# A change to a kernel

A Trainium2 kernel in raw Bass for eight cores. Each change is traced through the code before it is run; then its result is given, and at the end why.

## The inputs

From the reference program:

~~~python
kernel_name = 'mk_conv_preact_d1_conv_nchw128_79d41f'
_drawn_inputs = setup_inputs
def setup_inputs(seed: int = 0):
    np.random.seed(seed)
    _w = jnp.asarray
    def _rec_inputs():
        import jax
        import jax.numpy as jnp
        _gk = jax.random.key(seed)
        x = -8.268e-05 + 0.9999 * jax.random.normal(jax.random.fold_in(_gk, 1), (8, 128, 224, 224), jnp.float32)
        return x
    x = _rec_inputs()
    def _L0_conv_setup():
        import jax, jax.numpy as jnp
        import numpy as np
        WS = 7
        NUM_HEADS = 4
        key = jax.random.key(seed)
        k1, k2, k3 = jax.random.split(key, 3)
        B, C, H, W = (8, 128, 224, 224)
        x = jax.random.normal(k1, (B, C, H, W), dtype=jnp.float32)
        w_qkv = jax.random.normal(k2, (3 * C, C), dtype=jnp.float32) * C ** (-0.5)
        w_proj = jax.random.normal(k3, (C, C), dtype=jnp.float32) * C ** (-0.5)
        return {'x': x, 'w_qkv': w_qkv, 'w_proj': w_proj}
    _L0_conv_all = _L0_conv_setup()
    _L0_conv_in = {k: v for k, v in _L0_conv_all.items() if k in ('w_qkv', 'w_proj', )}
    del _L0_conv_all
    return {
        "x": x,
        "L0_conv_w_qkv": _L0_conv_in["w_qkv"],
        "L0_conv_w_proj": _L0_conv_in["w_proj"],
    }
def setup_inputs(seed=0):
    import zlib
    import numpy as np
    out = dict(_drawn_inputs(seed))
    spreads = {}
    factors = {}
    for name, (base, spread) in spreads.items():
        noise = np.random.default_rng([zlib.crc32(name.encode()), seed]).standard_normal(out[name].shape)
        drawn = base * np.exp(spread * noise) if base else spread * noise
        out[name] = jnp.asarray(drawn.astype(out[name].dtype))
    for name, factor in factors.items():
        out[name] = (out[name] * factor).astype(out[name].dtype)
    return out
~~~

## The kernel

This version passes the check below.

~~~python
import concourse.bass as bass
from concourse import mybir
from contextlib import ExitStack
FP32 = mybir.dt.float32
FP32R = mybir.dt.float32r
ALU = mybir.AluOpType
ACT = mybir.ActivationFunctionType
AX = mybir.AxisListType
WS = 7
N = WS * WS
NH = 4
GROUPS = 32
EPS = 1e-5
def window_attention_groupnorm_kernel(nc, x, w_qkv_t, w_proj_t, group_mean, out):
    P, PIXELS = x.shape
    C = P
    HD = C // NH
    SCALE = HD ** -0.5
    OCT = 8
    TOK = OCT * N
    UNIT = 2 * OCT
    UTOK = UNIT * N
    NUNIT = PIXELS // UTOK
    PAIRS = UNIT // 2
    PN = PAIRS * N
    HALF = P // 2
    UPS = 2
    STRIP = UPS * UTOK
    STRIPS = PIXELS // STRIP
    SLOTS = STRIPS // 2
    PIECES = STRIP // TOK
    COUNTS = PIXELS // TOK
    SLACK = HALF - N + 1
    BANK = 512
    RING = 2
    EXPS = 4
    assert NUNIT * UTOK == PIXELS and STRIPS * STRIP == PIXELS and STRIPS == 2 * SLOTS
    WARM_COUNT, WARM_MEAN, WARM_COEF = 24, 10, 4
    DEV, SPREAD, GROUP_STEPS = 1, 2, 4
    COEF_STEPS = 2
    ctx = ExitStack()
    with ctx:
        def sb(name, shape, dtype=FP32):
            return ctx.enter_context(nc.sbuf_tensor(name, shape, dtype))
        def pb(name, shape):
            return ctx.enter_context(nc.psum_tensor(name, shape, FP32))
        def sem(name):
            return ctx.enter_context(nc.semaphore(name))
        w_qkv = sb("w_qkv", [P, 3 * C])
        w_proj = sb("w_proj", [P, C])
        w_high = sb("w_high", [P, 2, C], FP32R)
        w_low = sb("w_low", [P, 2, C], FP32R)
        bias = sb("bias", [P, 2])
        group = sb("group", [P, P])
        bn = sb("bn", [P, COUNTS, 6])
        mv = sb("mv", [P, 2])
        minus_mean = sb("minus_mean", [P, 1])
        dev = sb("dev", [P, 1])
        spread = sb("spread", [P, 1])
        gvar = sb("gvar", [P, 1])
        minus_half = sb("minus_half", [P, 1])
        coef = sb("coef", [P, 2])
        pixels = sb("pixels", [P, SLOTS, STRIP])
        xn = sb("xn", [P, 2, UNIT, HALF])
        xn_high = sb("xn_high", [P, 2, UTOK], FP32R)
        xn_low = sb("xn_low", [P, 2, UTOK], FP32R)
        keys = sb("keys", [P, 2, UTOK + SLACK])
        queries = sb("queries", [P, 2, UTOK])
        values = sb("values", [P, RING, PAIRS, C])
        expd = sb("expd", [P, EXPS, NH, PN])
        att = sb("att", [P, RING, NH, PN])
        smax = sb("smax", [P, PN])
        half = sb("half", [P, 2, PN])
        den = sb("den", [P, 2, PN])
        rden = sb("rden", [P, 2, PN])
        att_out = sb("att_out", [P, 2, PAIRS, 2, N])
        ps_s = pb("ps_scores", [P, NH, BANK])
        ps_o = pb("ps_out", [P, 2, BANK])
        ps_even = pb("ps_even", [P, BANK])
        ps_odd = pb("ps_odd", [P, BANK])
        GCOL = BANK - 1
        s_w = sem("weights_loaded")
        s_pad = sem("pads_set")
        s_x = [sem(f"strip_loaded{i}") for i in range(SLOTS)]
        s_piece = [sem(f"last_counted_octet_loaded{i}") for i in range(PIECES)]
        s_st = [sem(f"strip_stored{i}") for i in range(SLOTS)]
        s_bn = sem("strip_counted")
        s_mv = sem("channel_stats_ready")
        s_gm = sem("group_mean_in_psum")
        s_c = sem("group_steps_done")
        s_gv = sem("group_var_in_psum")
        s_cp = sem("coef_steps_done")
        s_wh = sem("weights_high_ready")
        s_wl = sem("weights_low_ready")
        s_bias_ps = sem("bias_in_psum")
        s_bias = sem("bias_copied")
        s_xh = sem("unit_high_ready")
        s_k_ps = sem("octet_k_in_psum")
        s_q_ps = sem("octet_q_in_psum")
        s_v_ps = sem("octet_v_in_psum")
        s_s = sem("scores_in_psum")
        s_max = sem("max_ready")
        s_sub = sem("max_subtracted")
        s_e = sem("exp_ready")
        s_half = sem("half_sums_ready")
        s_den = sem("denominator_ready")
        s_r = sem("reciprocal_ready")
        s_o_ps = sem("attended_in_psum")
        s_p = sem("projected")
        s_low = sem("unit_low_ready")
        s_xn = sem("unit_normalised")
        s_even = sem("even_bank_copied")
        s_odd = sem("odd_bank_copied")
        s_free = sem("scores_used")
        s_att = sem("attention_ready")
        s_o = sem("attended_copied")
        s_res = sem("residual_added")
        def need(eng, semaphore, value):
            if value > 0:
                eng.wait_ge(semaphore, value)
        def plain(ap):
            return ap.bitcast(FP32)
        def octet_pixels(g):
            return pixels[:, g // PIECES % SLOTS, g % PIECES * TOK:(g % PIECES + 1) * TOK]
        def unit_pixels(u):
            return pixels[:, u // UPS % SLOTS, u % UPS * UTOK:(u % UPS + 1) * UTOK]
        def by_window(ap):
            return ap.rearrange("p (w n) -> p w n", n=N)
        def unit_tokens(u):
            return xn[:, u % 2, :, 0:N]
        counted = list(range(SLOTS, STRIPS)) + list(range(SLOTS))
        def loads_before(s):
            return (2 if s < SLOTS else 3) - (s % SLOTS == counted[-1])
        def steps(stages):
            offsets = [offset for _, offset in stages]
            for t in range(-max(offsets), NUNIT - min(offsets)):
                for stage, offset in stages:
                    if 0 <= t + offset < NUNIT:
                        stage(t + offset)
        block = ctx.enter_context(nc.Block())
        @block.sync
        def _(sp):
            def load(s):
                sp.dma_start(pixels[:, s % SLOTS, :],
                             x[:, s * STRIP:(s + 1) * STRIP]).then_inc(s_x[s % SLOTS], 16)
            for n, s in enumerate(counted[:-1]):
                need(sp, s_bn, n - SLOTS + 1)
                load(s)
                if n == 1:
                    sp.dma_start(w_qkv[:, :], w_qkv_t).then_inc(s_w, 16)
                    sp.dma_start(w_proj[:, :], w_proj_t).then_inc(s_w, 16)
                    sp.dma_start(group[:, :], group_mean).then_inc(s_w, 16)
            sp.wait_ge(s_bn, SLOTS)
            for o in range(PIECES):
                g = counted[-1] * PIECES + o
                sp.dma_start(octet_pixels(g), x[:, g * TOK:(g + 1) * TOK]).then_inc(s_piece[o], 16)
            for s in range(STRIPS - 1):
                sp.wait_ge(s_o_ps, (s + 1) * UPS + 1)
                sp.dma_start(out[:, s * STRIP:(s + 1) * STRIP],
                             pixels[:, s % SLOTS, :]).then_inc(s_st[s % SLOTS], 16)
                if 0 < s <= SLOTS:
                    sp.wait_ge(s_st[s - 1], 16)
                    load(s - 1 + SLOTS)
            for u in range(NUNIT - UPS, NUNIT):
                sp.wait_ge(s_o_ps, min(u + 2, NUNIT))
                if u == NUNIT - 1:
                    sp.wait_ge(s_res, 1)
                sp.dma_start(out[:, u * UTOK:(u + 1) * UTOK],
                             unit_pixels(u)).then_inc(s_st[SLOTS - 1], 16)
            for slot in range(SLOTS):
                sp.wait_ge(s_st[slot], 16 * (1 + (UPS if slot == SLOTS - 1 else 1)))
        @block.gpsimd
        def _(pool):
            pool.memset(xn[:, :, :, N:], 0.0).then_inc(s_pad, 1)
            pool.memset(keys[:, :, UTOK:], 0.0).then_inc(s_pad, 1)
            pool.memset(minus_half[:, :], -0.5).then_inc(s_pad, 1)
            pool.wait_ge(s_pad, 3)
            def low_part(u):
                pool.wait_ge(s_xh, u + 1)
                pool.tensor_tensor(xn_low[:, u % RING, :], unit_pixels(u), plain(xn_high[:, u % RING, :]),
                                   ALU.subtract).then_inc(s_low, 1)
            for u in range(RING):
                low_part(u)
            pool.wait_ge(s_c, GROUP_STEPS)
            pool.tensor_tensor(coef[:, 0:1], gvar[:, :], minus_half[:, :], ALU.pow).then_inc(s_cp, 1)
            pool.wait_ge(s_cp, 1)
            pool.tensor_tensor(coef[:, 1:2], minus_mean[:, :], coef[:, 0:1],
                               ALU.mult).then_inc(s_cp, 1)
            def sum_halves(u):
                a = expd[:, u % EXPS, :, :]
                pool.wait_ge(s_e, u + 1)
                need(pool, s_den, u)
                pool.tensor_tensor(half[:, :, :], a[:, 0:2, :], a[:, 2:4, :],
                                   ALU.add).then_inc(s_half, 1)
            def normalise_attention(u):
                pool.wait_ge(s_r, u + 1)
                need(pool, s_o_ps, u - RING + 1)
                pool.tensor_tensor(att[:, u % RING, :, :], expd[:, u % EXPS, :, :],
                                   rden[:, u % 2, :].unsqueeze(1).broadcast_to([P, NH, PN]),
                                   ALU.mult).then_inc(s_att, 1)
            def next_low_part(u):
                if u >= RING:
                    low_part(u)
            steps([(next_low_part, 3), (normalise_attention, -2), (sum_halves, 0)])
        @block.scalar
        def _(act):
            def loaded(u):
                s = u // UPS
                act.wait_ge(s_x[s % SLOTS], 16 * loads_before(s))
            def high_part(u):
                loaded(u)
                need(act, s_q_ps, 2 * (u - RING + 1))
                act.activation(xn_high[:, u % RING, :], unit_pixels(u), ACT.Copy).then_inc(s_xh, 1)
            for u in range(RING):
                high_part(u)
            act.wait_ge(s_w, 48)
            act.wait_ge(s_cp, 1)
            act.activation(w_high[:, :, :].rearrange("p a c -> p (a c)"), w_qkv[:, 0:2 * C],
                           ACT.Copy, scale=coef[:, 0:1]).then_inc(s_wh, 1)
            act.wait_ge(s_cp, COEF_STEPS)
            act.wait_ge(s_bias, 1)
            def next_high_part(u):
                if u >= RING:
                    high_part(u)
            def normalise(u):
                loaded(u)
                need(act, s_v_ps, 2 * (u - RING + 1))
                act.activation(unit_tokens(u), by_window(unit_pixels(u)), ACT.Identity,
                               scale=coef[:, 0:1], bias=coef[:, 1:2]).then_inc(s_xn, 1)
            def copy_q(u, o, ps, copied):
                act.wait_ge(s_q_ps, 2 * u + o + 1)
                need(act, s_s, u - RING + 1)
                act.activation(queries[:, u % RING, o * TOK:(o + 1) * TOK], ps[:, 0:TOK],
                               ACT.Identity, bias=bias[:, 0:1]).then_inc(copied, 1)
            def copy_k(u, o, ps, copied):
                act.wait_ge(s_k_ps, 2 * u + o + 1)
                need(act, s_s, u - RING + 1)
                act.activation(keys[:, u % RING, o * TOK:(o + 1) * TOK], ps[:, 0:TOK],
                               ACT.Identity, bias=bias[:, 1:2]).then_inc(copied, 1)
            def copy_v(u, o, ps, copied):
                act.wait_ge(s_v_ps, 2 * u + o + 1)
                need(act, s_o_ps, u - RING + 1)
                act.activation(values[:, u % RING, o * PAIRS // 2:(o + 1) * PAIRS // 2, :],
                               ps[:, :].rearrange("p (a c) -> p a c", c=C),
                               ACT.Copy).then_inc(copied, 1)
            def copy_first_k(u):
                copy_k(u, 0, ps_odd, s_odd)
            def copy_first_q(u):
                copy_q(u, 0, ps_even, s_even)
            def copy_second_q(u):
                copy_q(u, 1, ps_odd, s_odd)
            def copy_first_v(u):
                copy_v(u, 0, ps_even, s_even)
            def copy_second_v(u):
                copy_v(u, 1, ps_odd, s_odd)
            def copy_second_k(u):
                copy_k(u, 1, ps_even, s_even)
            def exp(u):
                a = expd[:, u % EXPS, :, :]
                act.wait_ge(s_sub, u + 1)
                act.activation(a, a, ACT.Exp, scale=-SCALE).then_inc(s_e, 1)
            def copy_attended(u):
                act.wait_ge(s_o_ps, u + 1)
                need(act, s_p, u - 1)
                act.activation(att_out[:, u % 2, :, :, :].rearrange("p a j n -> p j a n"),
                               ps_o[:, :, 0:PN].rearrange("p j (a n) -> p j a n", n=N),
                               ACT.Copy).then_inc(s_o, 1)
            steps([(copy_second_k, 0), (copy_second_v, -4), (exp, -2), (copy_attended, -5),
                   (copy_second_q, 0), (next_high_part, 2), (copy_first_v, -3), (copy_first_k, 1),
                   (copy_first_q, 1), (normalise, -2)])
        @block.tensor
        def _(pe):
            def keep_warm(matmuls):
                for _ in range(matmuls):
                    pe.matmul(ps_odd[:, 0:TOK], xn_high[:, 0, 0:C], xn_high[:, 0, 0:TOK],
                              start=True, stop=True)
            pe.wait_ge(s_xh, 1)
            pe.wait_ge(s_bn, STRIPS - 4)
            keep_warm(WARM_COUNT)
            pe.wait_ge(s_bn, STRIPS)
            keep_warm(WARM_MEAN)
            pe.wait_ge(s_w, 48)
            pe.wait_ge(s_mv, 1)
            pe.matmul(ps_o[:, 0, GCOL:GCOL + 1], group[:, :], mv[:, 0:1], start=True,
                      stop=True).then_inc(s_gm, 1)
            pe.wait_ge(s_c, SPREAD)
            pe.matmul(ps_o[:, 0, GCOL:GCOL + 1], group[:, :], spread[:, :], start=True,
                      stop=True).then_inc(s_gv, 1)
            pe.wait_ge(s_pad, 3)
            keep_warm(WARM_COEF)
            pe.wait_ge(s_cp, COEF_STEPS)
            for w in range(2):
                mm = pe.matmul(ps_o[:, 1, GCOL - w:GCOL - w + 1], w_qkv[:, w * C:(w + 1) * C],
                               coef[:, 1:2], start=True, stop=True)
            mm.then_inc(s_bias_ps, 1)
            pe.wait_ge(s_wl, 1)
            def three_passes(ps, w, u, o):
                high = xn_high[:, u % RING, o * TOK:(o + 1) * TOK]
                low = xn_low[:, u % RING, o * TOK:(o + 1) * TOK]
                pe.matmul(ps[:, 0:TOK], w_high[:, w, :], high, start=True, stop=False)
                pe.matmul(ps[:, 0:TOK], w_high[:, w, :], low, start=False, stop=False)
                return pe.matmul(ps[:, 0:TOK], w_low[:, w, :], high, start=False, stop=True)
            def project_v(u, o, ps):
                for a in range(PAIRS // 2):
                    w = o * OCT + 2 * a
                    mm = pe.matmul(ps[:, a * C:(a + 1) * C],
                                   xn[:, u % 2, w:w + 2, :].rearrange("p j n -> p (j n)"),
                                   w_qkv[:, 2 * C:3 * C], start=True, stop=True)
                return mm
            def first_k(u):
                pe.wait_ge(s_low, 1).then_inc(s_low, -1)
                if u > 0:
                    pe.wait_ge(s_odd, 1).then_inc(s_odd, -1)
                three_passes(ps_odd, 1, u, 0).then_inc(s_k_ps, 1)
            def first_q(u):
                if u > 0:
                    pe.wait_ge(s_even, 1).then_inc(s_even, -1)
                three_passes(ps_even, 0, u, 0).then_inc(s_q_ps, 1)
            def second_k(u):
                pe.wait_ge(s_even, 1).then_inc(s_even, -1)
                three_passes(ps_even, 1, u, 1).then_inc(s_k_ps, 1)
            def second_q(u):
                pe.wait_ge(s_odd, 1).then_inc(s_odd, -1)
                three_passes(ps_odd, 0, u, 1).then_inc(s_q_ps, 1)
            def first_v(u):
                pe.wait_ge(s_xn, 1).then_inc(s_xn, -1)
                pe.wait_ge(s_even, 1).then_inc(s_even, -1)
                project_v(u, 0, ps_even).then_inc(s_v_ps, 1)
            def second_v(u):
                pe.wait_ge(s_odd, 1).then_inc(s_odd, -1)
                project_v(u, 1, ps_odd).then_inc(s_v_ps, 1)
            def scores(u):
                if u > 0:
                    pe.wait_ge(s_free, 1).then_inc(s_free, -1)
                for a in range(PAIRS):
                    for j in range(2):
                        t = (2 * a + j) * N
                        for h in range(NH):
                            rows = slice(h * HD, (h + 1) * HD)
                            mm = pe.matmul(ps_s[j * HALF:(j + 1) * HALF, h, a * N:(a + 1) * N],
                                           keys[rows, u % RING, t:t + HALF],
                                           queries[rows, u % RING, t:t + N], start=True, stop=True)
                mm.then_inc(s_s, 1)
            def attend(u):
                if u == NUNIT - 1:
                    pe.wait_ge(s_even, 1).then_inc(s_even, -1)
                    pe.wait_ge(s_odd, 1).then_inc(s_odd, -1)
                pe.wait_ge(s_att, 1).then_inc(s_att, -1)
                if u > 0:
                    pe.wait_ge(s_res, 1).then_inc(s_res, -1)
                for a in range(PAIRS):
                    for j in range(2):
                        rows = slice(j * HALF, j * HALF + N)
                        for h in range(NH):
                            mm = pe.matmul(ps_o[h * HD:(h + 1) * HD, j, a * N:(a + 1) * N],
                                           values[rows, u % RING, a, h * HD:(h + 1) * HD],
                                           att[rows, u % RING, h, a * N:(a + 1) * N],
                                           start=True, stop=True)
                mm.then_inc(s_o_ps, 1)
            def project(u):
                pe.wait_ge(s_o, 1).then_inc(s_o, -1)
                tokens = att_out[:, u % RING, :, :, :].rearrange("p a j n -> p (a j n)")
                for o in range(2):
                    mm = pe.matmul(ps_o[:, o, 0:TOK], w_proj[:, :],
                                   tokens[:, o * TOK:(o + 1) * TOK], start=True, stop=True)
                mm.then_inc(s_p, 1)
            def step(t):
                for stage, offset in ((project, -5), (first_q, 1), (second_v, -3), (second_k, 1),
                                      (scores, 0), (attend, -4), (second_q, 1), (first_v, -2),
                                      (first_k, 2)):
                    if 0 <= t + offset < NUNIT:
                        stage(t + offset)
            FULL = 5
            TURNS = (NUNIT - 2 - FULL) // 2
            for t in range(-2, FULL):
                step(t)
            with pe.Fori(0, TURNS):
                step(FULL)
                step(FULL + 1)
            for t in range(FULL + 2 * TURNS, NUNIT + 5):
                step(t)
        @block.vector
        def _(dve):
            dve.wait_ge(s_pad, 3)
            for n, s in enumerate(counted):
                if n < STRIPS - 1:
                    dve.wait_ge(s_x[s % SLOTS], 16 * (n // SLOTS + 1))
                for o in range(PIECES):
                    if n == STRIPS - 1:
                        dve.wait_ge(s_piece[o], 16)
                    ins = dve.bn_stats(bn[:, n * PIECES + o, :], octet_pixels(s * PIECES + o))
                ins.then_inc(s_bn, 1)
            dve.wait_ge(s_bn, STRIPS)
            dve.bn_aggr(mv[:, :], bn[:, :, :].rearrange("p a t -> p (a t)")).then_inc(s_mv, 1)
            dve.wait_ge(s_mv, 1)
            dve.wait_ge(s_gm, 1)
            dve.tensor_tensor(dev[:, :], mv[:, 0:1], ps_o[:, 0, GCOL:GCOL + 1],
                              ALU.subtract).then_inc(s_c, 1)
            dve.wait_ge(s_c, DEV)
            dve.scalar_tensor_tensor(spread[:, :], dev[:, :], dev[:, :], mv[:, 1:2], ALU.mult,
                                     ALU.add).then_inc(s_c, 1)
            dve.tensor_tensor(minus_mean[:, :], dev[:, :], mv[:, 0:1], ALU.subtract).then_inc(s_c, 1)
            dve.wait_ge(s_gv, 1)
            dve.tensor_scalar(gvar[:, :], ps_o[:, 0, GCOL:GCOL + 1], EPS, None, ALU.add).then_inc(s_c, 1)
            dve.wait_ge(s_wh, 1)
            dve.scalar_tensor_tensor(w_low[:, :, :].rearrange("p a c -> p (a c)"), w_qkv[:, 0:2 * C],
                                     coef[:, 0:1], plain(w_high[:, :, :]).rearrange("p a c -> p (a c)"),
                                     ALU.mult, ALU.subtract).then_inc(s_wl, 1)
            dve.wait_ge(s_bias_ps, 1)
            dve.tensor_scalar(bias[:, 0:1], ps_o[:, 1, GCOL:GCOL + 1], 1.0, None, ALU.mult)
            dve.tensor_scalar(bias[:, 1:2], ps_o[:, 1, GCOL - 1:GCOL], 1.0, None,
                              ALU.mult).then_inc(s_bias, 1)
            def max_of_heads(u):
                dve.wait_ge(s_s, u + 1)
                need(dve, s_sub, u)
                dve.tensor_reduce(smax[:, :], ps_s[:, :, 0:PN].rearrange("p h n -> p n h"), AX.X,
                                  ALU.max).then_inc(s_max, 1)
            def subtract_max(u):
                dve.wait_ge(s_max, u + 1)
                need(dve, s_half, u - EXPS + 3)
                dve.tensor_tensor(expd[:, u % EXPS, :, :],
                                  smax[:, :].unsqueeze(1).broadcast_to([P, NH, PN]),
                                  ps_s[:, :, 0:PN], ALU.subtract).then_inc(s_sub, 1)
                if u < NUNIT - 1:
                    dve.wait_ge(s_sub, u + 1).then_inc(s_free, 1)
            def sum_heads(u):
                dve.wait_ge(s_half, u + 1)
                dve.tensor_tensor(den[:, u % 2, :], half[:, 0, :], half[:, 1, :],
                                  ALU.add).then_inc(s_den, 1)
            def reciprocal(u):
                dve.wait_ge(s_den, u + 1)
                dve.reciprocal(rden[:, u % 2, :], den[:, u % 2, :]).then_inc(s_r, 1)
            def add_residual(u):
                dve.wait_ge(s_p, u + 1)
                px = unit_pixels(u).rearrange("p (o t) -> p o t", o=2)
                dve.tensor_tensor(px, ps_o[:, :, 0:TOK], px, ALU.add).then_inc(s_res, 1)
            steps([(add_residual, -5), (reciprocal, -2), (max_of_heads, 0), (subtract_max, 0), (sum_heads, -1)])
def kernel(x, L0_conv_w_qkv, L0_conv_w_proj):
    import numpy as np
    import concourse.bacc as bacc
    from concourse.bass_utils import run_bass_kernel_spmd
    x = np.asarray(x)
    B, C, H, W = x.shape
    windows = x.reshape(B, C, H // WS, WS, W // WS, WS).transpose(0, 1, 2, 4, 3, 5)
    windows = np.ascontiguousarray(windows).reshape(B, C, H * W)
    size = C // GROUPS
    shared = {
        "w_qkv_t": np.ascontiguousarray(np.asarray(L0_conv_w_qkv).T),
        "w_proj_t": np.ascontiguousarray(np.asarray(L0_conv_w_proj).T),
        "group_mean": np.kron(np.eye(GROUPS, dtype=np.float32),
                              np.full((size, size), 1.0 / size, np.float32)),
    }
    maps = [{"x": windows[b], **shared} for b in range(B)]
    nc = bacc.Bacc("TRN2", target_bir_lowering=False, num_devices=B)
    args = [nc.dram_tensor(n, a.shape, FP32, kind="ExternalInput").ap() for n, a in maps[0].items()]
    out = nc.dram_tensor("out", windows.shape[1:], FP32, kind="ExternalOutput").ap()
    window_attention_groupnorm_kernel(nc, *args, out)
    r = run_bass_kernel_spmd(nc, maps, core_ids=list(range(B)))
    y = np.stack([r.results[b]["out"] for b in range(B)])
    y = y.reshape(B, C, H // WS, W // WS, WS, WS).transpose(0, 1, 2, 4, 3, 5)
    return np.ascontiguousarray(y).reshape(B, C, H, W)
~~~

## The check

Each version is built for the chip and then run in the instruction-level simulator with its race detector on. The run must end, and the outputs must be finite and agree with the reference within bounds. A version can fail by a data race, a semaphore race, a deadlock, NaN or inf, wrong values, a read of memory that it has not written, or a refusal by the build. The simulator fills memory that was never written with NaN and refuses most reads of bytes that still belong to an earlier tile.

## Change 1, to the kernel above

~~~diff
--- before.py
+++ after.py
@@ -34,10 +34,14 @@
     BANK = 512
     RING = 2
     EXPS = 4
+    VALS = 3
+    EVEN = OCT * (N + 1)
     assert NUNIT * UTOK == PIXELS and STRIPS * STRIP == PIXELS and STRIPS == 2 * SLOTS
-    WARM_COUNT, WARM_MEAN, WARM_COEF = 24, 10, 4
-    DEV, SPREAD, GROUP_STEPS = 1, 2, 4
-    COEF_STEPS = 2
+    EARLY = 26
+    EARLY_SHARE, LATE_SHARE = EARLY / STRIPS, (STRIPS - EARLY) / STRIPS
+    WARM_COUNT, WARM_MEAN, WARM_COEF = 10, 3, 2
+    EARLY_STEPS, LATE_STEPS = 2, 4
+    DEV, SPREAD, MINUS_MEAN, GROUP_STEPS = 3, 4, 5, 6
     ctx = ExitStack()
     with ctx:
         def sb(name, shape, dtype=FP32):
@@ -48,30 +52,36 @@
             return ctx.enter_context(nc.semaphore(name))
         w_qkv = sb("w_qkv", [P, 3 * C])
         w_proj = sb("w_proj", [P, C])
-        w_high = sb("w_high", [P, 2, C], FP32R)
-        w_low = sb("w_low", [P, 2, C], FP32R)
-        bias = sb("bias", [P, 2])
-        group = sb("group", [P, P])
-        bn = sb("bn", [P, COUNTS, 6])
+        w_high = sb("w_high", [P, 3, C], FP32R)
+        w_low = sb("w_low", [P, 3, C], FP32R)
+        mv_early = sb("mv_early", [P, 2])
+        mv_share = sb("mv_share", [P, 2])
+        mv_late = sb("mv_late", [P, 2])
         mv = sb("mv", [P, 2])
+        apart = sb("apart", [P, 1])
+        between = sb("between", [P, 1])
+        var = sb("var", [P, 1])
         minus_mean = sb("minus_mean", [P, 1])
         dev = sb("dev", [P, 1])
         spread = sb("spread", [P, 1])
         gvar = sb("gvar", [P, 1])
         minus_half = sb("minus_half", [P, 1])
-        coef = sb("coef", [P, 2])
+        coef = sb("coef", [P, 1])
         pixels = sb("pixels", [P, SLOTS, STRIP])
-        xn = sb("xn", [P, 2, UNIT, HALF])
-        xn_high = sb("xn_high", [P, 2, UTOK], FP32R)
-        xn_low = sb("xn_low", [P, 2, UTOK], FP32R)
+        xn_high = sb("xn_high", [P, RING, UNIT, HALF], FP32R)
+        xn_low = sb("xn_low", [P, RING, UNIT, HALF], FP32R)
+        centred = sb("centred", [P, UTOK])
         keys = sb("keys", [P, 2, UTOK + SLACK])
         queries = sb("queries", [P, 2, UTOK])
+        values_made = sb("values_made", [P, VALS, PAIRS, C])
         values = sb("values", [P, RING, PAIRS, C])
         expd = sb("expd", [P, EXPS, NH, PN])
+        bn = expd[:, EXPS - 1, 0:2, :].rearrange("p h n -> p (h n)")[:, 0:6 * COUNTS]
+        group = expd[:, EXPS - 1, 2, 0:P]
         att = sb("att", [P, RING, NH, PN])
         smax = sb("smax", [P, PN])
         half = sb("half", [P, 2, PN])
-        den = sb("den", [P, 2, PN])
+        den = sb("den", [P, PN])
         rden = sb("rden", [P, 2, PN])
         att_out = sb("att_out", [P, 2, PAIRS, 2, N])
         ps_s = pb("ps_scores", [P, NH, BANK])
@@ -85,15 +95,15 @@
         s_piece = [sem(f"last_counted_octet_loaded{i}") for i in range(PIECES)]
         s_st = [sem(f"strip_stored{i}") for i in range(SLOTS)]
         s_bn = sem("strip_counted")
+        s_early = sem("early_stats_steps_done")
         s_mv = sem("channel_stats_ready")
         s_gm = sem("group_mean_in_psum")
         s_c = sem("group_steps_done")
         s_gv = sem("group_var_in_psum")
-        s_cp = sem("coef_steps_done")
+        s_cp = sem("coef_ready")
         s_wh = sem("weights_high_ready")
         s_wl = sem("weights_low_ready")
-        s_bias_ps = sem("bias_in_psum")
-        s_bias = sem("bias_copied")
+        s_xc = sem("unit_centred")
         s_xh = sem("unit_high_ready")
         s_k_ps = sem("octet_k_in_psum")
         s_q_ps = sem("octet_q_in_psum")
@@ -107,8 +117,9 @@
         s_r = sem("reciprocal_ready")
         s_o_ps = sem("attended_in_psum")
         s_p = sem("projected")
+        s_val = [sem(f"values_moved{i}") for i in range(RING)]
+        s_last_v = sem("last_values_copied")
         s_low = sem("unit_low_ready")
-        s_xn = sem("unit_normalised")
         s_even = sem("even_bank_copied")
         s_odd = sem("odd_bank_copied")
         s_free = sem("scores_used")
@@ -120,14 +131,14 @@
                 eng.wait_ge(semaphore, value)
         def plain(ap):
             return ap.bitcast(FP32)
+        def unit_part(split, u):
+            return split[:, u % RING, :, 0:N]
         def octet_pixels(g):
             return pixels[:, g // PIECES % SLOTS, g % PIECES * TOK:(g % PIECES + 1) * TOK]
         def unit_pixels(u):
             return pixels[:, u // UPS % SLOTS, u % UPS * UTOK:(u % UPS + 1) * UTOK]
         def by_window(ap):
             return ap.rearrange("p (w n) -> p w n", n=N)
-        def unit_tokens(u):
-            return xn[:, u % 2, :, 0:N]
         counted = list(range(SLOTS, STRIPS)) + list(range(SLOTS))
         def loads_before(s):
             return (2 if s < SLOTS else 3) - (s % SLOTS == counted[-1])
@@ -149,7 +160,7 @@
                 if n == 1:
                     sp.dma_start(w_qkv[:, :], w_qkv_t).then_inc(s_w, 16)
                     sp.dma_start(w_proj[:, :], w_proj_t).then_inc(s_w, 16)
-                    sp.dma_start(group[:, :], group_mean).then_inc(s_w, 16)
+                    sp.dma_start(group, group_mean).then_inc(s_w, 16)
             sp.wait_ge(s_bn, SLOTS)
             for o in range(PIECES):
                 g = counted[-1] * PIECES + o
@@ -171,21 +182,23 @@
                 sp.wait_ge(s_st[slot], 16 * (1 + (UPS if slot == SLOTS - 1 else 1)))
         @block.gpsimd
         def _(pool):
-            pool.memset(xn[:, :, :, N:], 0.0).then_inc(s_pad, 1)
+            pool.memset(plain(xn_high[:, :, :, N:]), 0.0).then_inc(s_pad, 1)
+            pool.memset(plain(xn_low[:, :, :, N:]), 0.0).then_inc(s_pad, 1)
             pool.memset(keys[:, :, UTOK:], 0.0).then_inc(s_pad, 1)
             pool.memset(minus_half[:, :], -0.5).then_inc(s_pad, 1)
-            pool.wait_ge(s_pad, 3)
+            pool.wait_ge(s_pad, 4)
+            pool.wait_ge(s_c, GROUP_STEPS)
+            pool.tensor_tensor(coef[:, :], gvar[:, :], minus_half[:, :], ALU.pow).then_inc(s_cp, 1)
+            def values_moved(u):
+                if u >= 0:
+                    pool.wait_ge(s_val[u % RING], 16 * (u // RING + 1))
             def low_part(u):
-                pool.wait_ge(s_xh, u + 1)
-                pool.tensor_tensor(xn_low[:, u % RING, :], unit_pixels(u), plain(xn_high[:, u % RING, :]),
-                                   ALU.subtract).then_inc(s_low, 1)
-            for u in range(RING):
-                low_part(u)
-            pool.wait_ge(s_c, GROUP_STEPS)
-            pool.tensor_tensor(coef[:, 0:1], gvar[:, :], minus_half[:, :], ALU.pow).then_inc(s_cp, 1)
-            pool.wait_ge(s_cp, 1)
-            pool.tensor_tensor(coef[:, 1:2], minus_mean[:, :], coef[:, 0:1],
-                               ALU.mult).then_inc(s_cp, 1)
+                if u > 0:
+                    pool.wait_ge(s_xc, u)
+                    pool.wait_ge(s_xh, u + 1)
+                    values_moved(u - 4)
+                    pool.tensor_tensor(unit_part(xn_low, u), by_window(centred[:, :]),
+                                       plain(unit_part(xn_high, u)), ALU.subtract).then_inc(s_low, 1)
             def sum_halves(u):
                 a = expd[:, u % EXPS, :, :]
                 pool.wait_ge(s_e, u + 1)
@@ -195,13 +208,12 @@
             def normalise_attention(u):
                 pool.wait_ge(s_r, u + 1)
                 need(pool, s_o_ps, u - RING + 1)
+                if u >= NUNIT - 4:
+                    values_moved(u)
                 pool.tensor_tensor(att[:, u % RING, :, :], expd[:, u % EXPS, :, :],
                                    rden[:, u % 2, :].unsqueeze(1).broadcast_to([P, NH, PN]),
                                    ALU.mult).then_inc(s_att, 1)
-            def next_low_part(u):
-                if u >= RING:
-                    low_part(u)
-            steps([(next_low_part, 3), (normalise_attention, -2), (sum_halves, 0)])
+            steps([(low_part, 1), (sum_halves, -1), (normalise_attention, -2)])
         @block.scalar
         def _(act):
             def loaded(u):
@@ -209,52 +221,64 @@
                 act.wait_ge(s_x[s % SLOTS], 16 * loads_before(s))
             def high_part(u):
                 loaded(u)
-                need(act, s_q_ps, 2 * (u - RING + 1))
-                act.activation(xn_high[:, u % RING, :], unit_pixels(u), ACT.Copy).then_inc(s_xh, 1)
-            for u in range(RING):
-                high_part(u)
+                need(act, s_v_ps, 2 * (u - RING + 1))
+                act.activation(unit_part(xn_high, u), by_window(unit_pixels(u)), ACT.Identity,
+                               bias=minus_mean[:, :]).then_inc(s_xh, 1)
+            act.wait_ge(s_c, MINUS_MEAN)
+            high_part(0)
             act.wait_ge(s_w, 48)
             act.wait_ge(s_cp, 1)
-            act.activation(w_high[:, :, :].rearrange("p a c -> p (a c)"), w_qkv[:, 0:2 * C],
-                           ACT.Copy, scale=coef[:, 0:1]).then_inc(s_wh, 1)
-            act.wait_ge(s_cp, COEF_STEPS)
-            act.wait_ge(s_bias, 1)
+            act.activation(w_high[:, :, :].rearrange("p a c -> p (a c)"), w_qkv[:, :],
+                           ACT.Copy, scale=coef[:, :]).then_inc(s_wh, 1)
+            def centre(u):
+                if u > 0:
+                    loaded(u)
+                    if u > 1:
+                        act.wait_ge(s_k_ps, 2 * (u - 1) + 1)
+                    act.activation(centred[:, :], unit_pixels(u), ACT.Identity,
+                                   bias=minus_mean[:, :]).then_inc(s_xc, 1)
             def next_high_part(u):
-                if u >= RING:
+                if u > 0:
                     high_part(u)
-            def normalise(u):
-                loaded(u)
-                need(act, s_v_ps, 2 * (u - RING + 1))
-                act.activation(unit_tokens(u), by_window(unit_pixels(u)), ACT.Identity,
-                               scale=coef[:, 0:1], bias=coef[:, 1:2]).then_inc(s_xn, 1)
+            def projected(ps):
+                return ps[:, 0:EVEN].rearrange("p (w n) -> p w n", w=OCT)[:, :, 0:N]
             def copy_q(u, o, ps, copied):
                 act.wait_ge(s_q_ps, 2 * u + o + 1)
                 need(act, s_s, u - RING + 1)
-                act.activation(queries[:, u % RING, o * TOK:(o + 1) * TOK], ps[:, 0:TOK],
-                               ACT.Identity, bias=bias[:, 0:1]).then_inc(copied, 1)
+                act.activation(by_window(queries[:, u % RING, o * TOK:(o + 1) * TOK]), projected(ps),
+                               ACT.Copy).then_inc(copied, 1)
             def copy_k(u, o, ps, copied):
                 act.wait_ge(s_k_ps, 2 * u + o + 1)
                 need(act, s_s, u - RING + 1)
-                act.activation(keys[:, u % RING, o * TOK:(o + 1) * TOK], ps[:, 0:TOK],
-                               ACT.Identity, bias=bias[:, 1:2]).then_inc(copied, 1)
+                act.activation(by_window(keys[:, u % RING, o * TOK:(o + 1) * TOK]), projected(ps),
+                               ACT.Copy).then_inc(copied, 1)
             def copy_v(u, o, ps, copied):
                 act.wait_ge(s_v_ps, 2 * u + o + 1)
-                need(act, s_o_ps, u - RING + 1)
-                act.activation(values[:, u % RING, o * PAIRS // 2:(o + 1) * PAIRS // 2, :],
+                if u >= VALS:
+                    act.wait_ge(s_val[(u - VALS) % RING], 16 * ((u - VALS) // RING + 1))
+                act.activation(values_made[:, u % VALS, o * PAIRS // 2:(o + 1) * PAIRS // 2, :],
                                ps[:, :].rearrange("p (a c) -> p a c", c=C),
                                ACT.Copy).then_inc(copied, 1)
             def copy_first_k(u):
-                copy_k(u, 0, ps_odd, s_odd)
+                copy_k(u, 0, ps_even, s_even)
             def copy_first_q(u):
-                copy_q(u, 0, ps_even, s_even)
+                copy_q(u, 0, ps_odd, s_odd)
             def copy_second_q(u):
-                copy_q(u, 1, ps_odd, s_odd)
+                copy_q(u, 1, ps_even, s_even)
             def copy_first_v(u):
-                copy_v(u, 0, ps_even, s_even)
+                copy_v(u, 0, ps_even, s_even if u < NUNIT - 1 else s_last_v)
             def copy_second_v(u):
-                copy_v(u, 1, ps_odd, s_odd)
+                copy_v(u, 1, ps_odd, s_odd if u < NUNIT - 1 else s_last_v)
+            def move_values(u):
+                if u < NUNIT - 1:
+                    act.wait_ge(s_q_ps, 2 * (u + 1) + 1)
+                else:
+                    act.wait_ge(s_last_v, 2)
+                need(act, s_o_ps, u - RING + 1)
+                act.dma_start(values[:, u % RING, :, :],
+                              values_made[:, u % VALS, :, :]).then_inc(s_val[u % RING], 16)
             def copy_second_k(u):
-                copy_k(u, 1, ps_even, s_even)
+                copy_k(u, 1, ps_odd, s_odd)
             def exp(u):
                 a = expd[:, u % EXPS, :, :]
                 act.wait_ge(s_sub, u + 1)
@@ -265,71 +289,68 @@
                 act.activation(att_out[:, u % 2, :, :, :].rearrange("p a j n -> p j a n"),
                                ps_o[:, :, 0:PN].rearrange("p j (a n) -> p j a n", n=N),
                                ACT.Copy).then_inc(s_o, 1)
-            steps([(copy_second_k, 0), (copy_second_v, -4), (exp, -2), (copy_attended, -5),
-                   (copy_second_q, 0), (next_high_part, 2), (copy_first_v, -3), (copy_first_k, 1),
-                   (copy_first_q, 1), (normalise, -2)])
+            steps([(copy_first_k, 0), (copy_first_q, 0), (centre, 1), (copy_second_q, 0),
+                   (copy_second_k, 0), (next_high_part, 1), (copy_attended, -4), (move_values, -2),
+                   (exp, -1), (copy_first_v, 0), (copy_second_v, 0)])
         @block.tensor
         def _(pe):
             def keep_warm(matmuls):
                 for _ in range(matmuls):
-                    pe.matmul(ps_odd[:, 0:TOK], xn_high[:, 0, 0:C], xn_high[:, 0, 0:TOK],
+                    pe.matmul(ps_odd[:, 0:2 * C], w_qkv[:, 0:C], w_qkv[:, 0:2 * C],
                               start=True, stop=True)
-            pe.wait_ge(s_xh, 1)
+            pe.wait_ge(s_w, 48)
             pe.wait_ge(s_bn, STRIPS - 4)
             keep_warm(WARM_COUNT)
             pe.wait_ge(s_bn, STRIPS)
             keep_warm(WARM_MEAN)
-            pe.wait_ge(s_w, 48)
             pe.wait_ge(s_mv, 1)
-            pe.matmul(ps_o[:, 0, GCOL:GCOL + 1], group[:, :], mv[:, 0:1], start=True,
+            pe.matmul(ps_o[:, 0, GCOL:GCOL + 1], group, mv[:, 0:1], start=True,
                       stop=True).then_inc(s_gm, 1)
             pe.wait_ge(s_c, SPREAD)
-            pe.matmul(ps_o[:, 0, GCOL:GCOL + 1], group[:, :], spread[:, :], start=True,
+            pe.matmul(ps_o[:, 0, GCOL:GCOL + 1], group, spread[:, :], start=True,
                       stop=True).then_inc(s_gv, 1)
-            pe.wait_ge(s_pad, 3)
             keep_warm(WARM_COEF)
-            pe.wait_ge(s_cp, COEF_STEPS)
-            for w in range(2):
-                mm = pe.matmul(ps_o[:, 1, GCOL - w:GCOL - w + 1], w_qkv[:, w * C:(w + 1) * C],
-                               coef[:, 1:2], start=True, stop=True)
-            mm.then_inc(s_bias_ps, 1)
+            pe.wait_ge(s_pad, 4)
             pe.wait_ge(s_wl, 1)
             def three_passes(ps, w, u, o):
-                high = xn_high[:, u % RING, o * TOK:(o + 1) * TOK]
-                low = xn_low[:, u % RING, o * TOK:(o + 1) * TOK]
-                pe.matmul(ps[:, 0:TOK], w_high[:, w, :], high, start=True, stop=False)
-                pe.matmul(ps[:, 0:TOK], w_high[:, w, :], low, start=False, stop=False)
-                return pe.matmul(ps[:, 0:TOK], w_low[:, w, :], high, start=False, stop=True)
+                high = xn_high[:, u % RING, o * OCT:(o + 1) * OCT, 0:N + 1]
+                low = xn_low[:, u % RING, o * OCT:(o + 1) * OCT, 0:N + 1]
+                to = ps[:, 0:EVEN].rearrange("p (w n) -> p w n", w=OCT)
+                pe.matmul(to, w_high[:, w, :], high, start=True, stop=False)
+                pe.matmul(to, w_high[:, w, :], low, start=False, stop=False)
+                return pe.matmul(to, w_low[:, w, :], high, start=False, stop=True)
             def project_v(u, o, ps):
                 for a in range(PAIRS // 2):
                     w = o * OCT + 2 * a
-                    mm = pe.matmul(ps[:, a * C:(a + 1) * C],
-                                   xn[:, u % 2, w:w + 2, :].rearrange("p j n -> p (j n)"),
-                                   w_qkv[:, 2 * C:3 * C], start=True, stop=True)
+                    high = xn_high[:, u % RING, w:w + 2, :].rearrange("p j n -> p (j n)")
+                    low = xn_low[:, u % RING, w:w + 2, :].rearrange("p j n -> p (j n)")
+                    to = ps[:, a * C:(a + 1) * C]
+                    pe.matmul(to, high, w_high[:, 2, :], start=True, stop=False)
+                    pe.matmul(to, high, w_low[:, 2, :], start=False, stop=False)
+                    mm = pe.matmul(to, low, w_high[:, 2, :], start=False, stop=True)
                 return mm
             def first_k(u):
                 pe.wait_ge(s_low, 1).then_inc(s_low, -1)
                 if u > 0:
+                    pe.wait_ge(s_even, 1).then_inc(s_even, -1)
+                three_passes(ps_even, 1, u, 0).then_inc(s_k_ps, 1)
+            def first_q(u):
+                if u > 0:
                     pe.wait_ge(s_odd, 1).then_inc(s_odd, -1)
-                three_passes(ps_odd, 1, u, 0).then_inc(s_k_ps, 1)
-            def first_q(u):
-                if u > 0:
-                    pe.wait_ge(s_even, 1).then_inc(s_even, -1)
-                three_passes(ps_even, 0, u, 0).then_inc(s_q_ps, 1)
+                three_passes(ps_odd, 0, u, 0).then_inc(s_q_ps, 1)
+            def second_q(u):
+                pe.wait_ge(s_even, 1).then_inc(s_even, -1)
+                three_passes(ps_even, 0, u, 1).then_inc(s_q_ps, 1)
             def second_k(u):
-                pe.wait_ge(s_even, 1).then_inc(s_even, -1)
-                three_passes(ps_even, 1, u, 1).then_inc(s_k_ps, 1)
-            def second_q(u):
                 pe.wait_ge(s_odd, 1).then_inc(s_odd, -1)
-                three_passes(ps_odd, 0, u, 1).then_inc(s_q_ps, 1)
+                three_passes(ps_odd, 1, u, 1).then_inc(s_k_ps, 1)
             def first_v(u):
-                pe.wait_ge(s_xn, 1).then_inc(s_xn, -1)
-                pe.wait_ge(s_even, 1).then_inc(s_even, -1)
                 project_v(u, 0, ps_even).then_inc(s_v_ps, 1)
             def second_v(u):
-                pe.wait_ge(s_odd, 1).then_inc(s_odd, -1)
                 project_v(u, 1, ps_odd).then_inc(s_v_ps, 1)
             def scores(u):
+                pe.wait_ge(s_even, 1).then_inc(s_even, -1)
+                pe.wait_ge(s_odd, 1).then_inc(s_odd, -1)
                 if u > 0:
                     pe.wait_ge(s_free, 1).then_inc(s_free, -1)
                 for a in range(PAIRS):
@@ -342,9 +363,6 @@
                                            queries[rows, u % RING, t:t + N], start=True, stop=True)
                 mm.then_inc(s_s, 1)
             def attend(u):
-                if u == NUNIT - 1:
-                    pe.wait_ge(s_even, 1).then_inc(s_even, -1)
-                    pe.wait_ge(s_odd, 1).then_inc(s_odd, -1)
                 pe.wait_ge(s_att, 1).then_inc(s_att, -1)
                 if u > 0:
                     pe.wait_ge(s_res, 1).then_inc(s_res, -1)
@@ -365,51 +383,71 @@
                                    tokens[:, o * TOK:(o + 1) * TOK], start=True, stop=True)
                 mm.then_inc(s_p, 1)
             def step(t):
-                for stage, offset in ((project, -5), (first_q, 1), (second_v, -3), (second_k, 1),
-                                      (scores, 0), (attend, -4), (second_q, 1), (first_v, -2),
-                                      (first_k, 2)):
+                for stage, offset in ((first_k, 0), (first_q, 0), (second_q, 0), (second_k, 0),
+                                      (attend, -4), (scores, 0), (first_v, 0), (second_v, 0),
+                                      (project, -4)):
                     if 0 <= t + offset < NUNIT:
                         stage(t + offset)
             FULL = 5
-            TURNS = (NUNIT - 2 - FULL) // 2
-            for t in range(-2, FULL):
+            TURNS = (NUNIT - FULL) // 2
+            for t in range(FULL):
                 step(t)
             with pe.Fori(0, TURNS):
                 step(FULL)
                 step(FULL + 1)
-            for t in range(FULL + 2 * TURNS, NUNIT + 5):
+            for t in range(FULL + 2 * TURNS, NUNIT + 4):
                 step(t)
         @block.vector
         def _(dve):
-            dve.wait_ge(s_pad, 3)
+            dve.wait_ge(s_pad, 4)
+            def aggregate(to, first, last):
+                return dve.bn_aggr(to, bn[:, 6 * first * PIECES:6 * last * PIECES])
             for n, s in enumerate(counted):
                 if n < STRIPS - 1:
                     dve.wait_ge(s_x[s % SLOTS], 16 * (n // SLOTS + 1))
                 for o in range(PIECES):
                     if n == STRIPS - 1:
                         dve.wait_ge(s_piece[o], 16)
-                    ins = dve.bn_stats(bn[:, n * PIECES + o, :], octet_pixels(s * PIECES + o))
+                    ins = dve.bn_stats(bn[:, 6 * (n * PIECES + o):6 * (n * PIECES + o + 1)],
+                                       octet_pixels(s * PIECES + o))
                 ins.then_inc(s_bn, 1)
+                if n == EARLY:
+                    dve.wait_ge(s_bn, EARLY)
+                    aggregate(mv_early[:, :], 0, EARLY).then_inc(s_early, 1)
+                    dve.wait_ge(s_early, 1)
+                    dve.tensor_scalar(mv_share[:, :], mv_early[:, :], EARLY_SHARE, None,
+                                      ALU.mult).then_inc(s_early, 1)
             dve.wait_ge(s_bn, STRIPS)
-            dve.bn_aggr(mv[:, :], bn[:, :, :].rearrange("p a t -> p (a t)")).then_inc(s_mv, 1)
+            aggregate(mv_late[:, :], EARLY, STRIPS).then_inc(s_early, 1)
+            dve.wait_ge(s_early, 3)
+            dve.scalar_tensor_tensor(mv[:, :], mv_late[:, :], LATE_SHARE, mv_share[:, :], ALU.mult,
+                                     ALU.add).then_inc(s_mv, 1)
+            dve.tensor_tensor(apart[:, :], mv_early[:, 0:1], mv_late[:, 0:1],
+                              ALU.subtract).then_inc(s_early, 1)
+            dve.wait_ge(s_early, LATE_STEPS)
+            dve.scalar_tensor_tensor(between[:, :], apart[:, :], EARLY_SHARE * LATE_SHARE, apart[:, :],
+                                     ALU.mult, ALU.mult).then_inc(s_c, 1)
             dve.wait_ge(s_mv, 1)
+            dve.wait_ge(s_c, 1)
+            dve.tensor_tensor(var[:, :], between[:, :], mv[:, 1:2], ALU.add).then_inc(s_c, 1)
             dve.wait_ge(s_gm, 1)
             dve.tensor_tensor(dev[:, :], mv[:, 0:1], ps_o[:, 0, GCOL:GCOL + 1],
                               ALU.subtract).then_inc(s_c, 1)
             dve.wait_ge(s_c, DEV)
-            dve.scalar_tensor_tensor(spread[:, :], dev[:, :], dev[:, :], mv[:, 1:2], ALU.mult,
+            dve.scalar_tensor_tensor(spread[:, :], dev[:, :], dev[:, :], var[:, :], ALU.mult,
                                      ALU.add).then_inc(s_c, 1)
             dve.tensor_tensor(minus_mean[:, :], dev[:, :], mv[:, 0:1], ALU.subtract).then_inc(s_c, 1)
             dve.wait_ge(s_gv, 1)
             dve.tensor_scalar(gvar[:, :], ps_o[:, 0, GCOL:GCOL + 1], EPS, None, ALU.add).then_inc(s_c, 1)
+            dve.wait_ge(s_c, MINUS_MEAN)
+            dve.wait_ge(s_xh, 1)
+            dve.scalar_tensor_tensor(unit_part(xn_low, 0), by_window(unit_pixels(0)), minus_mean[:, :],
+                                     plain(unit_part(xn_high, 0)), ALU.add,
+                                     ALU.subtract).then_inc(s_low, 1)
             dve.wait_ge(s_wh, 1)
-            dve.scalar_tensor_tensor(w_low[:, :, :].rearrange("p a c -> p (a c)"), w_qkv[:, 0:2 * C],
-                                     coef[:, 0:1], plain(w_high[:, :, :]).rearrange("p a c -> p (a c)"),
+            dve.scalar_tensor_tensor(w_low[:, :, :].rearrange("p a c -> p (a c)"), w_qkv[:, :],
+                                     coef[:, :], plain(w_high[:, :, :]).rearrange("p a c -> p (a c)"),
                                      ALU.mult, ALU.subtract).then_inc(s_wl, 1)
-            dve.wait_ge(s_bias_ps, 1)
-            dve.tensor_scalar(bias[:, 0:1], ps_o[:, 1, GCOL:GCOL + 1], 1.0, None, ALU.mult)
-            dve.tensor_scalar(bias[:, 1:2], ps_o[:, 1, GCOL - 1:GCOL], 1.0, None,
-                              ALU.mult).then_inc(s_bias, 1)
             def max_of_heads(u):
                 dve.wait_ge(s_s, u + 1)
                 need(dve, s_sub, u)
@@ -417,7 +455,7 @@
                                   ALU.max).then_inc(s_max, 1)
             def subtract_max(u):
                 dve.wait_ge(s_max, u + 1)
-                need(dve, s_half, u - EXPS + 3)
+                need(dve, s_den, u - EXPS + 3)
                 dve.tensor_tensor(expd[:, u % EXPS, :, :],
                                   smax[:, :].unsqueeze(1).broadcast_to([P, NH, PN]),
                                   ps_s[:, :, 0:PN], ALU.subtract).then_inc(s_sub, 1)
@@ -425,16 +463,18 @@
                     dve.wait_ge(s_sub, u + 1).then_inc(s_free, 1)
             def sum_heads(u):
                 dve.wait_ge(s_half, u + 1)
-                dve.tensor_tensor(den[:, u % 2, :], half[:, 0, :], half[:, 1, :],
+                need(dve, s_r, u)
+                dve.tensor_tensor(den[:, :], half[:, 0, :], half[:, 1, :],
                                   ALU.add).then_inc(s_den, 1)
             def reciprocal(u):
                 dve.wait_ge(s_den, u + 1)
-                dve.reciprocal(rden[:, u % 2, :], den[:, u % 2, :]).then_inc(s_r, 1)
+                dve.reciprocal(rden[:, u % 2, :], den[:, :]).then_inc(s_r, 1)
             def add_residual(u):
                 dve.wait_ge(s_p, u + 1)
                 px = unit_pixels(u).rearrange("p (o t) -> p o t", o=2)
                 dve.tensor_tensor(px, ps_o[:, :, 0:TOK], px, ALU.add).then_inc(s_res, 1)
-            steps([(add_residual, -5), (reciprocal, -2), (max_of_heads, 0), (subtract_max, 0), (sum_heads, -1)])
+            steps([(max_of_heads, 0), (subtract_max, 0), (add_residual, -4), (sum_heads, -1),
+                   (reciprocal, -1)])
 def kernel(x, L0_conv_w_qkv, L0_conv_w_proj):
     import numpy as np
     import concourse.bacc as bacc
~~~

### Trace

1. Hunks in order.
 - Constants: `VALS = 3`, `EVEN = 400`, split statistics and renumbered `s_c` steps.
 - Buffers: `w_high`/`w_low` grow to three blocks, `bias` and `xn` go, and `xn_high`/`xn_low` become `[P, 2, 16, 64]`. `centred` and `values_made` are added, `bn` and `group` become views of `expd` slot 3, and `den` becomes single.
 - Semaphores: `s_early`, `s_xc`, `s_val[2]` and `s_last_v` are added; `s_bias*` and `s_xn` go.
 - SP: the `group` load target moves.
 - Pool: four memsets, a new `low_part`, new offsets.
 - ACT: centring, pad-skipping copies, a DMA `move_values`, new order.
 - PE: 8x50 moving operands, V in three passes, new bank hand-offs, step order and loop bounds.
 - DVE: split aggregation, low part of unit 0, moved stages.

2. Numbers: PIXELS = 50176, TOK = 392, UTOK = 784, NUNIT = 64, STRIP = 1568, STRIPS = 32, SLOTS = 16, COUNTS = 128, PN = 392.

3. Space, in bytes per partition.
 - Weights: 1536+512+1536+1536 = 5120. `pixels` 100352 gives 105472.
 - `xn_high`+`xn_low` 16384: 121856. `centred` 3136: 124992. `keys` 6400: 131392. `queries` 6272: 137664.
 - `values_made` 12288: 149952. `values` 8192: 158144. `expd` 25088: 183232. `att` 12544: 195776.
 - `smax` 1568, `half` 3136, `den` 1568, `rden` 3136, `att_out` 6272: 211456.
 - Thirteen small tensors, at 32 bytes each, add 416: 211872.
 The Trainium skill's SBUF page gives about 208 KiB usable, 212992. It fits with about 1,000 to spare.

4. Do the views in `expd` slot 3 clash? `bn` needs 6*128 = 768 of the 784 words in heads 0 and 1; `group` takes 128 words of head 2. The first other write is `subtract_max(3)` on DVE. DVE has by then passed `s_early` 3 (both aggregations) and `s_gv` 1 (PE's last read of `group`, itself after `s_w` 48). No overlap.

5. Statistics. At n = 26, `wait_ge(s_bn, EARLY)` covers the first 26 strips of `counted`, and the aggregate reads words 0:624. `s_early` runs 1 aggregate, 2 share, 3 late aggregate, 4 `apart`; every dependent read has its wait. `between` + weighted variance is the law of total variance with shares 26/32 and 6/32. `s_c` runs 1 `between`, 2 `var`, 3 `dev`, 4 `spread`, 5 `minus_mean`, 6 `gvar`, agreeing with DEV, SPREAD, MINUS_MEAN and GROUP_STEPS. `minus_mean` = dev − mean = −group mean. ACT's `high_part(0)` waits for 5 and Pool's power for 6.

6. Arithmetic: q, k and v become (coef·W)ᵀ(x − group mean), with `coef` on the contraction channel, so no bias is needed. The pads at columns 49 to 63 of both halves are zeroed before `s_pad` 4, which PE awaits. Moving operand 8x50 = 400 and V's 4x128 = 512 columns each stay in one bank. `projected` drops column 49. The rows of `values` beyond the first 49 of each 64 come out zero and are not read by `attend`. The memset writes zeros through an FP32 bitcast of an FP32R tensor; the Trainium skill does not say that this is refused, and zero is exact either way.

7. PE banks in a step t: `first_k` even, `first_q` odd, `second_q` even, `second_k` odd, `first_v` even, `second_v` odd. ACT copies in the same alternation. `second_q` takes `s_even` from `copy_first_k`, `second_k` takes `s_odd` from `copy_first_q`, and `scores` takes both from the second copies before V writes. Next step's `first_k`/`first_q` take the two V increments. Unit 63's V copies increment `s_last_v`, so no token is left over. Each counter alternates 0 and 1. `ps_o` runs attend, `s_o`, project, `s_p`, residual, `s_res`, next attend.

8. Can `s_low` be met by the wrong increment, since DVE gives the first and Pool the rest? `low_part(1)` needs `s_xc` 1, from `centre(1)`, which ACT reaches after `copy_first_k(0)`, hence after `first_k(0)` consumed DVE's token. At u generally, `centre(u+1)` follows `copy_first_q(u)`. Only one token exists at a time.

9. `centred` has one slot. `centre(u)` waits for `s_k_ps` 2(u−1)+1, that is `first_k(u−1)`, which itself took `low_part(u−1)`'s token. Unit 1 needs none, because DVE handled unit 0 from `pixels`. For the split buffers, `high_part(u)` waits for `s_v_ps` 2(u−1), the last reader of unit u−2; Pool's `xn_low` write follows through `s_xh`. Both closed.

10. The V move. `move_values(u)` awaits `s_q_ps` 2(u+1)+1; `first_q(u+1)` and the earlier `first_k(u+1)` consumed both V copies' increments, so `values_made` is complete. `s_o_ps` ≥ u−1 frees `values` slot u%2 from attend(u−2). `copy_v(u)` waits for the move of u−3, issued an iteration earlier.

11. Does `attend(u)` see landed values? No wait of its own names `s_val`. For u ≤ 59, `low_part(u+4)` waits `values_moved(u)`, and `first_k(u+4)` precedes `attend(u)` in step u+4. For u ≥ 60 `normalise_attention` waits. Could two DMAs on one `s_val` be in flight, which the DMA page warns of? move(u+2) needs attend(u), which already implies move(u) was fully awaited: move(2) through `low_part(4)`, move(62) through normalise(60), move(63) through normalise(61). They never overlap.

12. Softmax slots. `subtract_max(u)` waits `s_den` ≥ u−1, so sum_heads(u−2), sum_halves(u−2) on Pool iteration u−1; normalise(u−4) ran on iteration u−2. Its completion before the later Pool instruction's rests on each core's queue being FIFO, and an instruction completes only when all cores do. `rden`: reciprocal(u) follows sum_halves(u) at iteration u+1, after normalise(u−2) at u. `den`: `need(dve, s_r, u)`.

13. Deadlock, middle trip t. ACT's copies need PE's projections of t, which need `low_part(t)` from Pool iteration t−1. `copy_attended(t−4)` needs attend(t−4), whose normalise is in Pool iteration t−2 and whose residual t−5 is in DVE iteration t−1. project(t−4) ends PE's step after that copy; max(t) precedes residual(t−4), and scores(t) precedes project(t−4). exp(t−1) needs only subtract(t−1). Pool's normalise(t−2) needs attend(t−4) and `reciprocal(t−2)`. No cycle. Tail: normalise(63) at Pool 65 needs move(63) at ACT 65, needing attend(61) at PE 65, whose normalise was at Pool 63.

14. PE loop: TURNS = 29, covering t = 5 to 62, then 63 to 67. Loop indices are modulo 2 only and all stages are in range. Stores: strip s waits attend(2s+2), which consumed residual 2s+1; the pixel readers `centre`/`high_part` finished earlier.

15. The riskiest access is attend's read of `values`, filled by an asynchronous DMA; `values_moved(u - 4)` in `low_part` together with PE's `first_k` order closes it, and the `u >= NUNIT - 4` branch closes the tail. Residual doubt lies in the FP32 memset into an FP32R tensor and the thin SBUF margin. The forecast is that the version passes.

Verdict before the run: it passes the check (chance of passing: 83 in 100).

### Result

The version passed the check.

## Why change 1 passed

A near version failed with a semaphore race:

~~~text
SemaphoreRace: Pool (I-249) waits for semaphore $161 values_moved >= 16, which can be met by Activation (I-927) (incremented it to 16) and also by Activation (I-953) (incremented it to 32): on hardware the wait may pass after either.
~~~

From that version to this one:

~~~diff
--- before.py
+++ after.py
@@ -118,5 +118,5 @@
         s_o_ps = sem("attended_in_psum")
         s_p = sem("projected")
-        s_val = sem("values_moved")
+        s_val = [sem(f"values_moved{i}") for i in range(RING)]
         s_last_v = sem("last_values_copied")
         s_low = sem("unit_low_ready")
@@ -190,9 +190,12 @@
             pool.wait_ge(s_c, GROUP_STEPS)
             pool.tensor_tensor(coef[:, :], gvar[:, :], minus_half[:, :], ALU.pow).then_inc(s_cp, 1)
+            def values_moved(u):
+                if u >= 0:
+                    pool.wait_ge(s_val[u % RING], 16 * (u // RING + 1))
             def low_part(u):
                 if u > 0:
                     pool.wait_ge(s_xc, u)
                     pool.wait_ge(s_xh, u + 1)
-                    need(pool, s_val, 16 * (u - 3))
+                    values_moved(u - 4)
                     pool.tensor_tensor(unit_part(xn_low, u), by_window(centred[:, :]),
                                        plain(unit_part(xn_high, u)), ALU.subtract).then_inc(s_low, 1)
@@ -207,5 +210,5 @@
                 need(pool, s_o_ps, u - RING + 1)
                 if u >= NUNIT - 4:
-                    pool.wait_ge(s_val, 16 * (u + 1))
+                    values_moved(u)
                 pool.tensor_tensor(att[:, u % RING, :, :], expd[:, u % EXPS, :, :],
                                    rden[:, u % 2, :].unsqueeze(1).broadcast_to([P, NH, PN]),
@@ -252,5 +255,6 @@
             def copy_v(u, o, ps, copied):
                 act.wait_ge(s_v_ps, 2 * u + o + 1)
-                need(act, s_val, 16 * (u - VALS + 1))
+                if u >= VALS:
+                    act.wait_ge(s_val[(u - VALS) % RING], 16 * ((u - VALS) // RING + 1))
                 act.activation(values_made[:, u % VALS, o * PAIRS // 2:(o + 1) * PAIRS // 2, :],
                                ps[:, :].rearrange("p (a c) -> p a c", c=C),
@@ -273,5 +277,5 @@
                 need(act, s_o_ps, u - RING + 1)
                 act.dma_start(values[:, u % RING, :, :],
-                              values_made[:, u % VALS, :, :]).then_inc(s_val, 16)
+                              values_made[:, u % VALS, :, :]).then_inc(s_val[u % RING], 16)
             def copy_second_k(u):
                 copy_k(u, 1, ps_odd, s_odd)
@@ -460,4 +464,5 @@
             def sum_heads(u):
                 dve.wait_ge(s_half, u + 1)
+                need(dve, s_r, u)
                 dve.tensor_tensor(den[:, :], half[:, 0, :], half[:, 1, :],
                                   ALU.add).then_inc(s_den, 1)
~~~

The easiest place to break is `act.dma_start(values[:, u % RING, :, :], ...)`, because two moves can be in flight.

In the near version all moves raise one `s_val`. Move 1 needs no attended unit (`u - RING + 1` is 0 there), and ACT issues it before its first wait on `s_val`, in `copy_v(3)`. So moves 0 and 1 can overlap. Pool's `need(pool, s_val, 16 * (u - 3))` asks for 16 at u = 4. The message says that wait can be met by Activation I-927 and also by I-953. They are moves 0 and 1: only the moves raise `s_val`, and these two bring it to 16 and 32.

Now `.then_inc(s_val[u % RING], 16)` gives them different semaphores. (The last hunk, `need(dve, s_r, u)`, guards the single `den` on DVE and has no part in this message.) The next user of semaphore 0 is move 2, which waits for `s_o_ps` 1, attend(0). PE runs `first_k(4)` before attend(0), and that consumes `low_part(4)`'s token, given only after `values_moved(0)`. The same chain holds to u = 59; from u = 60 `normalise_attention` waits itself. ACT's `copy_v(u)` wait precedes the issue of move u−1, the next on its semaphore.

The deciding rule comes from the message. The Trainium skill's DMA page agrees: one semaphore per in-flight slot, since a later DMA's early increments can fill an earlier count.

On a chip. No chip run of this version is shown, and a pass in the simulator leaves that open.

The trace in hindsight. The forecast was right. Step 11 decided it: "move(u+2) needs attend(u), which already implies move(u) was fully awaited" recounts correctly, including move 2 through `low_part(4)`, move 62 through normalise(60) and move 63 through normalise(61). It did not take ACT's own wait in `copy_v` separately; ACT's program order, given above, covers it.

The sum of 211872 bytes recounts, but 32 bytes for each of thirteen small tensors was a guess in step 3. The result settles that the build accepts the space and the FP32 memset through the bitcast of step 6, and that the checker finds no deadlock.

To carry over. When a change adds asynchronous DMAs that share a completion semaphore, check that the next DMA on that semaphore can be issued only after every wait for the earlier count has passed, or only after the DMAs that make up that count have completed; otherwise alternate semaphores, as here by unit parity.
